# A change to a kernel

A Trainium2 kernel in raw Bass. Each change is traced through the code before it is run; then its result is given, and at the end why.

## The inputs

The reference program's inputs, by name, type and shape:

~~~text
x: float32 [8, 256, 256]
ctx_768: float32 [8, 256, 192]
g_xattn: float32 [2]
g_ffn: float32 [2]
L0_xattn_q_w: float32 [256, 256]
L0_xattn_q_b: float32 [256]
L0_xattn_kv_w: float32 [192, 512]
L0_xattn_kv_b: float32 [512]
L0_xattn_proj_w: float32 [256, 256]
L0_xattn_proj_b: float32 [256]
L0_ffn_gate_w: float32 [8, 256]
L0_ffn_correction_bias: float32 [8]
L0_ffn_Wg: float32 [8, 256, 128]
L0_ffn_Wu: float32 [8, 256, 128]
L0_ffn_Wd: float32 [8, 128, 256]
L0_ffn_Wg_s: float32 [256, 128]
L0_ffn_Wu_s: float32 [256, 128]
L0_ffn_Wd_s: float32 [128, 256]
L1_xattn_Wq: float32 [256, 256]
L1_xattn_bq: float32 [256]
L1_xattn_Wk: float32 [192, 256]
L1_xattn_bk: float32 [256]
L1_xattn_Wv: float32 [192, 256]
L1_xattn_bv: float32 [256]
L1_xattn_Wo: float32 [256, 256]
L1_xattn_bo: float32 [256]
L1_ffn_Wr: float32 [256, 8]
L1_ffn_br: float32 [8]
L1_ffn_W1: float32 [8, 256, 1024]
L1_ffn_b1: float32 [8, 1024]
L1_ffn_W2: float32 [8, 1024, 256]
L1_ffn_b2: float32 [8, 256]
~~~

## The kernel

This version passes the check below. Parts that the changes do not touch are left out, as marked.

~~~python
from collections import defaultdict, namedtuple
from contextlib import ExitStack
import concourse.bass as bass
from concourse import mybir
F32 = mybir.dt.float32
F32R = mybir.dt.float32r
I32 = mybir.dt.int32
BF16 = mybir.dt.bfloat16
U32 = mybir.dt.uint32
ALU = mybir.AluOpType
ACT = mybir.ActivationFunctionType
AX = mybir.AxisListType.X
P = 128
LOG_P = 7
NB, S, D = 8, 256, 256
CTX = 192
H, HD = 16, 16
TT = S // P
NT = NB * TT
KC = D // P
E0, I0 = 8, 128
NG, TKG, TOPK0 = 4, 2, 4
E1, H1, TOPK1 = 8, 1024, 2
JH = H1 // P
SLOTS = 256
BT = SLOTS // P
BLOCKS = NB * S * TOPK1 // SLOTS + E1 - 1
COLS = BLOCKS * BT
PICKS = TOPK1 * NT
WIDE = D + E1
# ... lines 31 to 35 left out
FULL = 96
# ... lines 37 to 40 left out
GU_AT = (6, 7, 9, 10, 12, 13, 15, 16, 18)
Y_AT = (11, 12, 13, 14, 15, 16, 17, 19, 20)
FINISH_AT, FINISH_STEP = 16 * SL + 15, 3
# ... lines 44 to 49 stand in the diff
    return u % NB
def make_plan():
    at = defaultdict(list)
# ... lines 53 to 102 left out
NORMS = [n for g in sorted(PLAN) for stage, n in PLAN[g] if stage == "stats"]
NORM_NO = {n: i for i, n in enumerate(NORMS)}
XN_NO = {n: i for i, n in enumerate(n for n in NORMS if n[0] != "finish")}
SPLITS = {}
SEMAPHORES = """const ident_ready gates_in gates_ready x_in ctx_in0 ctx_in1 attn_w_in0 attn_w_in1 wq_ready ffn0_in
router_in pad_out stack_fill value_fill ctx_turned ctxT_ready ctxT_out ctxT_in0 ctxT_in1
# ... lines 109 to 111 left out
lower_in0 lower_in1 qk2_done clip_done exp_done pv_done taken values_turned recip_done normal_done attn_turned
attnT_ready wo_done o_added x0_ready z_ready z_out
gate_turned gate_wT_ready routed0 sig_exp route_chain cw_ready gu_done tanh_done half_done h_ready y_done x_acc
# ... lines 115 to 122 stand in the diff
        return "xnT_ready", NORM_NO[n] + 1
    return {
        "gate_turn": ("gate_wT_ready", 1), "spread_nan": ("keep_ready", 1),
# ... lines 126 to 145 left out
BANK_OF = share_banks()
def build(nc, a, out):
    es = ExitStack()
    first = ExitStack()
    sem = Semaphores(*[es.enter_context(nc.semaphore(name)) for name in SEMAPHORES])
    by_name = dict(zip(SEMAPHORES, sem))
    def sb(name, shape, dt=F32):
        return es.enter_context(nc.sbuf_tensor(name, shape, dt))
    def sba(name, shape, dt=F32):
        return first.enter_context(nc.sbuf_tensor(name, shape, dt))
    qk_dram = [nc.dram_tensor(f"qk_{l}", (NB, 4, D, S), F32).ap() for l in range(2)]
    max_dram = [nc.dram_tensor(f"max_{l}", (NB, 3 * H * TT, P), F32).ap() for l in range(2)]
    ctxT_dram = nc.dram_tensor("ctx_t", (NB, 2, P, S), F32).ap()
# ... lines 159 to 165 stand in the diff
    ones = sb("ones", [P, P])
    tg = sb("tg", [P, 4])
    zero_row = sb("zero_row", [P, WIDE])
    g_raw = sb("g_raw", [P, 4])
    minus_half = sb("minus_half", [P, TT])
    before = sb("before", [P, 8, 8])
    after = sb("after", [P, 8, 8])
    keep_row = sb("keep_row", [P, 1], I32)
    mask = sb("mask", [P, NT, E1], BF16)
    picks = sb("picks", [P, TOPK1, NT, E1])
    tri = sb("tri", [P, P], BF16)
    ones_bf = sb("ones_bf", [P, P], BF16)
    steps = sb("steps", [P, E1, NB * S // SLOTS])
    block_no = sb("block_no", [P, BLOCKS, E1])
    column_row = sb("column_row", [P, COLS])
# ... lines 181 to 183 left out
    spare_row = sb("spare_row", [P, 1])
    tile_start = sb("tile_start", [P, TOPK1 * NT])
# ... lines 186 to 206 left out
    split = [(sba(f"hi{i}", [P, KC, S], F32R), sba(f"lo{i}", [P, KC, S], F32R)) for i in range(2)]
# ... lines 208 to 246 left out
    over = sb("over", [P, E1, NB * S // SLOTS])
    cum = sb("cum", [P, E1, E1])
    slots_all = sb("slots_all", [P, NT, E1])
    slots_pick = sb("slots_pick", [P, TOPK1, NT, E1])
    slot_f = sb("slot_f", [P, PICKS])
    slot_i = sb("slot_i", [P, 3, PICKS], I32)
    place_tile = sb("place_tile", [P, 2, PICKS])
    at_place = sb("at_place", [P, PICKS, P], BF16)
    in_tile = sb("in_tile", [P, PICKS, COLS])
    in_tile_no = sb("in_tile_no", [P, PICKS, 2, COLS], BF16)
    ended = sb("ended", [P, BLOCKS, E1])
    block_e = sb("block_e", [P, BLOCKS])
    block_i = sb("block_i", [P, BLOCKS], I32)
    onehot = sb("onehot", [P, BLOCKS, E1])
    onehotT = sb("onehotT", [P, BLOCKS])
# ... lines 262 to 279 stand in the diff
    z_in = (sem.z_in0, sem.z_in1, sem.z_in2, sem.z_in3)
    attn_w_in = (sem.attn_w_in0, sem.attn_w_in1)
    ATTN_W, FFN0_W = 16 * 10, 16 * 12
# ... lines 283 to 285 left out
    def x_ready(engine, kind, n):
        if kind == "query" and n < NB:
            engine.wait_ge(sem.x_in, 16 * (n + 1))
        elif kind == "query":
            engine.wait_ge(sem.x_acc, N0 * (n - NB + 1))
        elif kind == "ffn0":
            engine.wait_ge(sem.x0_ready, n + 1)
        else:
            engine.wait_ge(sem.x_final, n + 1)
    def everything_is_stored(engine):
        engine.wait_ge(sem.counted, NB)
        engine.wait_ge(sem.weights1_done, NB)
# ... lines 298 to 304 stand in the diff
        def load_x(b):
            sp.dma_start(x_tiles(b), a["x"][b].rearrange("(t p) d -> p t d", p=P)).then_inc(sem.x_in, 16)
        def load_ctx(b):
# ... lines 308 to 333 left out
        def load_experts0():
            sp.dma_start(gate_rows, a["L0_ffn_gate_w"]).then_inc(sem.ffn0_in, 16)
            sp.dma_start(corr[:, :], a["L0_ffn_correction_bias"].partition_broadcast(P)).then_inc(sem.ffn0_in, 16)
            for k in range(KC):
# ... lines 338 to 340 left out
                    sp.dma_start(t[:, k, E0, :], shared[rows, :]).then_inc(sem.ffn0_in, 16)
            sp.dma_start(w_down0[:, 0:E0, :], a["L0_ffn_Wd"].rearrange("e i d -> i e d")).then_inc(sem.ffn0_in, 16)
            sp.dma_start(w_down0[:, E0, :], a["L0_ffn_Wd_s"]).then_inc(sem.ffn0_in, 16)
# ... lines 344 to 351 stand in the diff
                sp.wait_ge(sem.ctxT_ready, u + 1)
                sp.dma_start(ctxT_dram[b, 0], ctxT[u % 2][:, 0, :]).then_inc(sem.ctxT_out, 16)
                sp.dma_start(ctxT_dram[b, 1, 0:CTX - P], ctxT[u % 2][0:CTX - P, 1, :]).then_inc(sem.ctxT_out, 16)
# ... lines 355 to 360 left out
        def store_keys(u):
            l, b = layer_of(u), batch_of(u)
            sp.wait_ge(sem.k_hi, u + 1)
            sp.dma_start(qk_dram[l][b, 2].rearrange("(k p) s -> p k s", p=P),
                         split[0][0][:, :, :].bitcast(F32)).then_inc(sem.k_out, 16)
            sp.wait_ge(sem.k_lo, u + 1)
            sp.dma_start(qk_dram[l][b, 3].rearrange("(k p) s -> p k s", p=P),
                         split[0][1][:, :, :].bitcast(F32)).then_inc(sem.k_out, 16)
        def store_queries(u):
            l, b = layer_of(u), batch_of(u)
            sp.wait_ge(sem.q_hi, u + 1)
            sp.dma_start(qk_dram[l][b, 0].rearrange("(k p) s -> p k s", p=P),
                         split[1][0][:, :, :].bitcast(F32)).then_inc(sem.q_out, 16)
            sp.wait_ge(sem.q_lo, u + 1)
            sp.dma_start(qk_dram[l][b, 1].rearrange("(k p) s -> p k s", p=P),
                         split[1][1][:, :, :].bitcast(F32)).then_inc(sem.q_out, 16)
# ... lines 377 to 471 left out
        everything_is_stored(sp)
        sp.dma_start(b1[:, :], a["L1_ffn_b1"]).then_inc(sem.biases_in, 16)
# ... lines 474 to 488 stand in the diff
            no, freed = BANK_OF[stage, n]
            if freed:
                pe.wait_ge(by_name[freed[0]], freed[1])
            return banks[no]
        def ctx(u):
# ... lines 494 to 497 left out
            for t in range(TT):
                pe.transpose(bank[:, t * P:t * P + P], ctx_tok[u % 2][:, t, 0:P], ident[:, :])
            for t in range(TT):
                tr = pe.transpose(bank[0:CTX - P, S + t * P:S + t * P + P], ctx_tok[u % 2][:, t, P:CTX], ident[:, :])
            tr.then_inc(sem.ctx_turned, 1)
        def kprod(u):
# ... lines 504 to 510 left out
            for mt in range(KC):
                for k, r in CTX_CHUNKS:
                    mm = pe.matmul(bank[:, mt * S:mt * S + S], wkv[l][0:r, k, mt * P:mt * P + P], c[0:r, k, :],
                                   start=k == 0, stop=k == 1)
            mm.then_inc(sem.k_mm, 1)
        def vprod(u):
            l, c = layer_of(u), ctxT[u % 2]
            bank = open_bank("vprod", u)
            for kt in range(2):
                for k, r in CTX_CHUNKS:
                    mm = pe.matmul(bank[:, kt * D:kt * D + D], c[0:r, k, kt * P:kt * P + P], wkv[l][0:r, k, D:2 * D],
                                   start=k == 0, stop=k == 1)
            mm.then_inc(sem.v_mm, 1)
        def vmean(u):
            bank = open_bank("vmean", u)
            pe.wait_ge(sem.v_ready, u + 1)
            for kt in range(2):
                mm = pe.matmul(bank[0:32, 0:D].rearrange("p (h d) -> p h d", d=HD), inv_s[:, :],
                               values[u % 3][:, kt, :, 0:HD], start=kt == 0, stop=kt == 1)
            mm.then_inc(sem.mean_mm, 1)
        def turn(norm):
            kind, n = norm
# ... lines 533 to 535 left out
            for k in range(KC):
                for t in range(TT):
                    o = k * S + t * P
                    tr = pe.transpose(bank[:, o:o + P], src[:, t, k * P:k * P + P], ident[:, :])
            tr.then_inc(sem.turned, 1)
        def qprod(u):
            l, no = layer_of(u), NORM_NO["query", u]
            bank = open_bank("qprod", u)
            pe.wait_ge(sem.xnT_ready, no + 1)
            for mt in range(KC):
                for k in range(KC):
                    mm = pe.matmul(bank[:, mt * S:mt * S + S], wq[l][:, k, mt * P:mt * P + P], xnT[no % 3][:, k, :],
                                   start=k == 0, stop=k == 1)
            mm.then_inc(sem.q_mm, 1)
        def scores_by_query(u, h):
# ... lines 551 to 556 left out
            for t in range(TT):
                mm = pe.matmul(banks[i % 2][:, t * S:t * S + S], sq[0:FULL, h, t * P:t * P + P], sk[0:FULL, h, :],
                               start=True, stop=True)
            mm.then_inc(sem.qk1_done, 1)
        def shift_turn(u):
            bank = open_bank("shift_turn", u)
            pe.wait_ge(sem.shift_ready, 2 * (u + 1))
            pe.transpose(bank[0:3 * H * TT, 0:P], shift[:, :, :].rearrange("p j r -> p (j r)"),
                         ident[:, :]).then_inc(sem.shift_turned, 1)
        def scores_by_key(u, h):
# ... lines 567 to 573 left out
            for kt in range(2):
                mm = pe.matmul(banks[2 + i % 2][:, kt * S:kt * S + S], sk[:, h, kt * P:kt * P + P], sq[:, h, :],
                               start=True, stop=True)
            mm.then_inc(sem.qk2_done, 1)
        def weigh_values(u, h):
            i, c, half = H * u + h, h % 4, (h // 4) % 2
# ... lines 580 to 584 left out
            for kt in range(2):
                mm = pe.matmul(banks[4][32 * c:32 * c + 32, half * S:half * S + S], values[u % 3][:, kt, h, :],
                               probs[i % 3][:, kt, :], start=kt == 0, stop=kt == 1)
            mm.then_inc(sem.pv_done, 1)
        def turn_values(p):
            bank = open_bank("turn_values", p)
            pe.wait_ge(sem.taken, p + 1)
            for t in range(TT):
                for c in range(2):
                    o = (t * 2 + c) * P
                    tr = pe.transpose(bank[:, o:o + P], weighted[:, c, t * P:t * P + P], ident[:, :])
            tr.then_inc(sem.values_turned, 1)
        def attn_turn(u):
            bank = open_bank("attn_turn", u)
            pe.wait_ge(sem.normal_done, 2 * u + 2)
            for k in range(KC):
                for t in range(TT):
                    o = k * S + t * P
                    tr = pe.transpose(bank[:, o:o + P], attn[:, t, k * P:k * P + P], ident[:, :])
            tr.then_inc(sem.attn_turned, 1)
        def project(u):
            bank = open_bank("project", u)
            pe.wait_ge(sem.attnT_ready, u + 1)
            for t in range(TT):
                for k in range(KC):
                    mm = pe.matmul(bank[:, t * D:t * D + D], attnT[:, k, t * P:t * P + P], wo[layer_of(u)][:, k, :],
                                   start=k == 0, stop=k == 1)
            mm.then_inc(sem.wo_done, 1)
        def gate_turn(_):
            bank = open_bank("gate_turn", 0)
            pe.wait_ge(sem.ffn0_in, FFN0_W)
            for k in range(KC):
                tr = pe.transpose(bank[:, k * E0:k * E0 + E0], gate_rows[:, k * P:k * P + P], ident[0:E0, 0:E0])
            tr.then_inc(sem.gate_turned, 1)
        def route0(b):
            no = NORM_NO["ffn0", b]
            bank = open_bank("route0", b)
            pe.wait_ge(sem.gate_wT_ready, 1)
            pe.wait_ge(sem.xnT_ready, no + 1)
            for t in range(TT):
                for k in range(KC):
                    mm = pe.matmul(bank[:, t * E0:t * E0 + E0], xnT[no % 3][:, k, t * P:t * P + P], gate_wT[:, k, :],
                                   start=k == 0, stop=k == 1)
            mm.then_inc(sem.routed0, 1)
        def gate_up(i):
            b, n = divmod(i, N0)
            e, no = (n - 1 if n else E0), NORM_NO["ffn0", b]
            bank = open_bank("gate_up", i)
            pe.wait_ge(sem.xnT_ready, no + 1)
            for half, w in enumerate((w_gate0, w_up0)):
                for k in range(KC):
                    mm = pe.matmul(bank[:, half * S:half * S + S], w[:, k, e, :], xnT[no % 3][:, k, :],
                                   start=k == 0, stop=k == 1)
            mm.then_inc(sem.gu_done, 1)
        def down0(i):
# ... lines 640 to 643 left out
            for t in range(TT):
                mm = pe.matmul(bank[:, t * D:t * D + D], hidden0[i % 3][:, t * P:t * P + P], w_down0[:, e, :],
                               start=True, stop=True)
            mm.then_inc(sem.y_done, 1)
# ... lines 648 to 651 left out
        def mean_turn(_):
            bank = open_bank("mean_turn", 0)
            pe.wait_ge(sem.mean_in, 16)
            for k in range(KC):
                tr = pe.transpose(bank[:, k * NB:k * NB + NB], vm_in[:, k * P:k * P + P], ident[0:NB, 0:NB])
            tr.then_inc(sem.vm_turned, 1)
        def mean_project(_):
            bank = open_bank("mean_project", 0)
            pe.wait_ge(sem.vmT_ready, 1)
            for k in range(KC):
                mm = pe.matmul(bank[0:NB, 0:D], vmT[:, k, :], wo[1][:, k, :], start=k == 0, stop=k == 1)
            mm.then_inc(sem.alt_mm, 1)
        def logits1(b):
            no = NORM_NO["finish", b]
            bank = open_bank("logits1", b)
            pe.wait_ge(sem.router_in, 32)
            pe.wait_ge(sem.xnT_ready, no + 1)
            for t in range(TT):
                for k in range(KC):
                    mm = pe.matmul(bank[:, t * E1:t * E1 + E1], xnT[no % 3][:, k, t * P:t * P + P], wr[:, k, :],
                                   start=k == 0, stop=k == 1)
            mm.then_inc(sem.logits_mm, 1)
        def count1(b):
# ... lines 675 to 678 left out
            for t in range(TT * b, TT * b + TT):
# ... lines 680 to 682 left out
                if later:
                    pe.matmul(counts[:, (t + 1) * E1:NT * E1].rearrange("p (t e) -> p t e", e=E1), ones_bf[:, :],
                              mask[:, t:t + 1, :].broadcast_to([P, later, E1]), start=False, stop=False,
                              skip_group_check=True)
                mm = pe.matmul(counts[:, NT * E1:NT * E1 + E1], ones_bf[:, :], mask[:, t, :],
                               start=False, stop=t == NT - 1, skip_group_check=True)
            mm.then_inc(sem.counted, 1)
# ... lines 690 to 708 left out
        for j in range(JH):
            mm = pe.matmul(banks[7][:, j * BLOCKS:j * BLOCKS + BLOCKS], b1[:, j * P:j * P + P], onehotT[0:E1, :],
                           start=True, stop=True)
        mm.then_inc(sem.b1_mm, 1)
        pe.wait_ge(sem.tile_no_a, 1)
        pe.wait_ge(sem.tile_no_b, 1)
        for i in range(PICKS):
            if i % (PICKS // 4) == 0:
                pe.wait_ge(sem.at_place_ready, i // (PICKS // 4) + 1)
            mm = pe.matmul(banks[6][:, 0:2 * COLS], at_place[:, i, :], in_tile_no[:, i, :, :].rearrange("p a b -> p (a b)"),
                           start=i == 0, stop=i == PICKS - 1)
# ... lines 720 to 776 stand in the diff
            if layer_of(u):
                return
# ... lines 779 to 783 left out
            ac.activation(ctxT[u % 2][:, 0, :], bank[:, 0:S], ACT.Copy)
            ac.activation(ctxT[u % 2][0:CTX - P, 1, :], bank[0:CTX - P, S:2 * S], ACT.Copy).then_inc(sem.ctxT_ready, 1)
# ... lines 786 to 818 left out
        def vmean(u):
# ... lines 820 to 823 left out
            ac.activation(vmean_row[0:1, :], banks[BANK_OF["vmean", u][0]][0:1, 0:D], ACT.Copy).then_inc(
# ... lines 825 to 827 left out
        def turn(norm):
            no = NORM_NO[norm]
            if no >= 3:
                kind, n = NORMS[no - 3]
# ... lines 832 to 837 left out
            ac.wait_ge(sem.turned, no + 1)
            ac.activation(xnT[no % 3][:, :, :].rearrange("p k s -> p (k s)"), banks[BANK_OF["turn", norm][0]][:, :],
                          ACT.Copy).then_inc(sem.xnT_ready, 1)
        def shift_turn(u):
# ... lines 842 to 844 left out
            ac.activation(shiftT[:, :], banks[BANK_OF["shift_turn", u][0]][0:3 * H * TT, 0:P], ACT.Copy).then_inc(
# ... lines 846 to 857 left out
        def take(p):
# ... lines 859 to 861 left out
            ac.activation(weighted[:, :, :].rearrange("p g s -> p (g s)"), banks[4][:, :], ACT.Copy).then_inc(
                sem.taken, 1)
        def attn_turn(u):
# ... lines 865 to 867 left out
            ac.activation(attnT[:, :, :].rearrange("p k s -> p (k s)"), banks[BANK_OF["attn_turn", u][0]][:, :],
                          ACT.Copy).then_inc(sem.attnT_ready, 1)
        def gate_turn(_):
            ac.wait_ge(sem.gate_turned, 1)
            ac.activation(gate_wT[:, :, :].rearrange("p k e -> p (k e)"), banks[BANK_OF["gate_turn", 0][0]][:, 0:KC * E0],
                          ACT.Copy).then_inc(sem.gate_wT_ready, 1)
# ... lines 874 to 885 left out
        def mean_turn(_):
            ac.wait_ge(sem.vm_turned, 1)
            ac.activation(vmT[:, :, :].rearrange("p k b -> p (k b)"), banks[BANK_OF["mean_turn", 0][0]][:, 0:KC * NB],
                          ACT.Copy).then_inc(sem.vmT_ready, 1)
# ... lines 890 to 898 left out
        for g in range(SLOTS_IN_ALL):
            s, k = divmod(g, SL)
            if 2 <= s < UNITS + 2 and E_AT <= k < E_AT + H:
                exponentials(s - 2, k - E_AT)
            for stage, n in PLAN[g - 1]:
# ... lines 904 to 959 stand in the diff
        def link(op):
            links[0] += 1
# ... lines 962 to 964 left out
        def stats(norm):
            no = NORM_NO[norm]
            s, m, _ = norm_small[no % 3]
            x_ready(dv, *norm)
            b = norm[1] % NB
            if no >= 3:
                dv.wait_ge(sem.norm_done, no - 2)
# ... lines 972 to 974 left out
            dv.wait_ge(sem.stats_done, no + 1)
# ... lines 976 to 978 left out
        def normal(norm):
            kind, n = norm
            no = NORM_NO[norm]
# ... lines 982 to 993 left out
            dv.wait_ge(sem.rstd, no + 1)
# ... lines 995 to 1014 left out
        def vprod(u):
# ... lines 1016 to 1021 left out
            dv.tensor_tensor(values[u % 3][:, :, :, 0:HD], bank[:, :].rearrange("p (k h d) -> p k h d", k=2, d=HD),
                             vb[layer_of(u)][:, :].rearrange("p (h d) -> p h d", d=HD).unsqueeze(1)
                             .broadcast_to([P, 2, H, HD]), ALU.add).then_inc(sem.v_ready, 1)
# ... lines 1025 to 1031 left out
        def shifts(u):
# ... lines 1033 to 1040 left out
            dv.tensor_scalar(shift[:, 2, :], flat, -1.0, -CLAMP, ALU.mult, ALU.add).then_inc(sem.shift_ready, 1)
            dv.wait_ge(sem.shift_chain, u + 1 + (batch_of(u) + 1 if layer_of(u) else 0))
            dv.scalar_tensor_tensor(shift[:, 1, :].bitcast(F32R), flat, -1.0, shift[:, 0, :], ALU.mult,
                                    ALU.subtract).then_inc(sem.shift_ready, 1)
# ... lines 1045 to 1055 left out
        def turn_values(p):
            u, pair = divmod(p, 2)
# ... lines 1058 to 1150 left out
        def down0(i):
# ... lines 1152 to 1160 left out
            for t in range(TT):
                xt = x[:, TT * b + t, :]
# ... lines 1163 to 1189 left out
        def logits1(b):
# ... lines 1191 to 1210 left out
            dv.tensor_tensor(r1[:, 2, :, :], r1[:, 2, :, :], r1[:, 7, :, 0:1].broadcast_to([P, TT, E1]),
                             ALU.subtract).then_inc(sem.soft_ready, 1)
        def weights1(b):
# ... lines 1214 to 1223 left out
            dv.tensor_tensor(wide_rows[b % 4][:, :, D:WIDE], r1[:, 4, :, :], mask[:, tiles, :], ALU.mult).then_inc(
# ... lines 1225 to 1259 left out
        def table(op):
            chain[0] += 1
            op.then_inc(sem.table_chain, 1)
        def tabled():
            dv.wait_ge(sem.table_chain, chain[0])
# ... lines 1265 to 1293 left out
        dv.tensor_tensor(in_tile[:, :, :], place_tile[:, 1, :].unsqueeze(2).broadcast_to([P, PICKS, COLS]),
                         column_row[:, :].unsqueeze(1).broadcast_to([P, PICKS, COLS]), ALU.is_equal).then_inc(
# ... lines 1296 to 1301 left out
        table(dv.tensor_scalar(block_e[:, :], block_e[:, :], E1 - 1.0, None, ALU.min))
        tabled()
        dv.tensor_copy(block_i[:, :], block_e[:, :]).then_inc(sem.block_ready, 1)
        dv.tensor_scalar(onehotT[:, :], block_e[:, :], part_no[:, 0:1], None, ALU.is_equal).then_inc(sem.onehotT_ready, 1)
        table(dv.tensor_tensor(onehot[:, :, :], expert_row[:, :].unsqueeze(1).broadcast_to([P, BLOCKS, E1]),
                               block_e[:, :].unsqueeze(2).broadcast_to([P, BLOCKS, E1]), ALU.is_equal))
        quarter = PICKS // 4
        for q in range(4):
            part = slice(q * quarter, (q + 1) * quarter)
            dv.tensor_tensor(at_place[:, part, :], place_tile[:, 0, part].unsqueeze(2).broadcast_to([P, quarter, P]),
                             place_row[:, :].unsqueeze(1).broadcast_to([P, quarter, P]), ALU.is_equal).then_inc(
                sem.at_place_ready, 1)
        dv.wait_ge(sem.tokens_mm, 1)
        table(dv.tensor_scalar(tok[:, 0, :], banks[6][:, COLS:2 * COLS], 0.0, spare_row[:, 0:1], ALU.is_equal, ALU.mult))
        table(dv.tensor_copy(tok[:, 1, :], banks[6][:, 0:COLS]))
# ... lines 1317 to 1373 stand in the diff
        def made_const(op):
            made[0] += 1
            op.then_inc(sem.ident_ready, 1)
            po.wait_ge(sem.ident_ready, made[0])
        def triangle(t, size, pattern, multiplier):
            made_const(po.memset(t, 1.0))
            made_const(po.affine_select(out=t, in_=t, compare_op=ALU.is_gt, fill=0.0, base=0, pattern=pattern,
                                        channel_multiplier=multiplier))
        made_const(po.memset(ident[:, :], 0.0))
        made_const(po.affine_select(out=ident[:, :], in_=ident[:, :], compare_op=ALU.not_equal, fill=1.0, base=0,
                                    pattern=[[-1, P]], channel_multiplier=1))
        made_const(po.memset(ones_bf[:, :], 1.0))
        made_const(po.memset(ones[:, :], 1.0))
        made_const(po.memset(zero_row[:, :], 0.0))
        made_const(po.memset(minus_half[:, :], -0.5))
        made_const(po.memset(inv_s[:, :], 1.0 / S))
# ... lines 1390 to 1392 left out
        for t, pattern, base, by_partition in (
            (steps[:, :, :], [[0, E1], [SLOTS, NB * S // SLOTS]], 0, 0),
            (block_no[:, :, :], [[1, BLOCKS], [0, E1]], 0, 0),
            (column_row[:, :], [[1, COLS]], 0, 0),
# ... lines 1397 to 1404 stand in the diff
                allow_small_or_imprecise_dtypes=True).then_inc(sem.const, 1)
        roots = [0]
        def chained(op):
            roots[0] += 1
            op.then_inc(sem.rstd_chain, 1)
            po.wait_ge(sem.rstd_chain, roots[0])
        def stats(norm):
            no = NORM_NO[norm]
            _, m, r = norm_small[no % 3]
            if no >= 3:
                po.wait_ge(sem.norm_done, no - 2)
            po.wait_ge(sem.moments, no + 1)
            chained(po.tensor_scalar(r[:, 0, :], m[:, :, 1], EPS, None, ALU.add))
            chained(po.tensor_tensor(r[:, 1, :], r[:, 0, :], minus_half[:, :], ALU.pow))
            chained(po.tensor_tensor(r[:, 2, :], r[:, 1, :], r[:, 1, :], ALU.mult))
            chained(po.tensor_tensor(r[:, 2, :], r[:, 2, :], r[:, 0, :], ALU.mult))
            chained(po.tensor_scalar(r[:, 2, :], r[:, 2, :], -0.5, 1.5, ALU.mult, ALU.add))
            po.tensor_tensor(r[:, 3, :], r[:, 1, :], r[:, 2, :], ALU.mult).then_inc(sem.rstd, 1)
        def pick_z(b):
            po.wait_ge(sem.x_acc, N0 * (b + 1))
            po.wait_ge(sem.z_picked, b + 1)
            po.tensor_tensor(x_tiles(b), x_tiles(b), z_rows[b % 4], ALU.add).then_inc(sem.x_final, 1)
# ... lines 1427 to 1432 left out
        everything_is_stored(po)
        po.wait_ge(sem.in_tile_ready, 1)
        po.tensor_tensor(in_tile_no[:, :, 0, :], in_tile[:, :, :], tile_start[:, :].unsqueeze(2).broadcast_to(
# ... lines 1436 to 1461 stand in the diff
    import concourse.bacc as bacc
    from concourse.bass_utils import run_bass_kernel_spmd
    nc = bacc.Bacc("TRN2", target_bir_lowering=False, num_devices=1)
    arrays, aps = {}, {}
    for name, value in inputs.items():
# ... lines 1467 to 1473 stand in the diff
~~~

## The check

Each version is built for the chip and then run in the instruction-level simulator with its race detector on. The run must end, and the outputs must be finite and agree with the reference within bounds. A version can fail by a data race, a semaphore race, a deadlock, NaN or inf, wrong values, a read of memory that it has not written, or a refusal by the build. The simulator fills memory that was never written with NaN and refuses most reads of bytes that still belong to an earlier tile.

## Change 1, to the kernel above

~~~diff
--- before.py
+++ after.py
@@ -44,6 +44,7 @@
 LAST_FINISH = 18 * SL + 4
 N0 = E0 + 1
 CTX_CHUNKS = ((0, P), (1, CTX - P))
+NROWS = TOPK1 * NB * S
 def layer_of(u):
     return u // NB
 def batch_of(u):
@@ -115,8 +116,8 @@
 flag_ready flag_mm keep_ready mean_in vm_turned vmT_ready alt_mm zalt_ready zalt_chain zalt_out
 z_in0 z_in1 z_in2 z_in3 z_picked x_final x_out logits_mm logits_ready mask_ready soft_ready exp1_done counted
 weights1_done rows_out biases_in table_chain in_tile_ready tile_no_a tile_no_b block_ready onehotT_ready b1_mm b1_ready
-at_place_ready tokens_mm tokens_ready w_in0 w_in1 w1_hi w1_lo w2_hi w2_lo rows_in0 rows_in1 rows_in2 xs_turned
-xs_hi xs_lo own_chain own_ready up_mm relu_done h_hi h_lo down_mm y_ready added""".split()
+at_place_ready tokens_mm tokens_ready w1_in0 w1_in1 w1_in2 w2_in rows_in0 rows_in1 rows_in2 rows_in3 xs_turned
+xsT_ready own_chain own_ready up_mm relu_done down_mm y_ready added0 added1 added2 combined""".split()
 Semaphores = namedtuple("Semaphores", SEMAPHORES)
 def bank_release(stage, n):
     if stage == "turn":
@@ -159,7 +160,7 @@
     z_dram = nc.dram_tensor("z_rows", (NB, S, D), F32).ap()
     vmean_dram = nc.dram_tensor("vmean", (NB, D), F32).ap()
     zalt_dram = nc.dram_tensor("zalt_rows", (NB, D), F32).ap()
-    xn1_dram = nc.dram_tensor("rows1", (NB * S + P, WIDE), F32).ap()
+    xn1_dram = nc.dram_tensor("rows1", (NB * S, WIDE), F32).ap()
     banks = [es.enter_context(nc.psum_tensor(f"bank{i}", [P, 512], F32)) for i in range(8)]
     x = sb("x", [P, NT, D])
     ident = sb("ident", [P, P])
@@ -262,18 +263,17 @@
     b1_all = sb("b1_all", [P, JH, BLOCKS])
     tok = sb("tok", [P, 3, COLS])
     token_i = sb("token_i", [P, COLS], I32)
-    w1_raw = [sb(f"w1_{i}", [P, KC, H1]) for i in range(2)]
-    w2_raw = [sb(f"w2_{i}", [P, JH, D]) for i in range(2)]
-    w1_split = [(sb(f"w1_hi{i}", [P, KC, H1], F32R), sb(f"w1_lo{i}", [P, KC, H1], F32R)) for i in range(2)]
-    w2_split = [(sb(f"w2_hi{i}", [P, JH, D], F32R), sb(f"w2_lo{i}", [P, JH, D], F32R)) for i in range(2)]
-    xs_in = [sb(f"xs_in{i}", [P, BT, WIDE]) for i in range(3)]
-    xs_split = [(sb(f"xs_hi{i}", [P, KC, SLOTS], F32R), sb(f"xs_lo{i}", [P, KC, SLOTS], F32R)) for i in range(3)]
-    hidden1 = [(sb(f"h_hi{i}", [P, JH, SLOTS], F32R), sb(f"h_lo{i}", [P, JH, SLOTS], F32R)) for i in range(2)]
+    place_i = sb("place_i", [P, COLS], I32)
+    w1 = [sb(f"w1_{i}", [P, KC, H1]) for i in range(3)]
+    w2 = sb("w2", [P, E1, JH, D])
+    xs_in = [sb(f"xs_in{i}", [P, BT, WIDE]) for i in range(4)]
+    xsT = [sb(f"xsT{i}", [P, KC, SLOTS]) for i in range(3)]
+    hidden1 = [sb(f"hidden1_{i}", [P, JH, SLOTS]) for i in range(2)]
     own = [sb(f"own{i}", [P, 2, BT, E1]) for i in range(4)]
-    relu = [x[:, TT * i:TT * i + TT, :] for i in range(4)]
-    ysb = [x[:, TT * i:TT * i + TT, :] for i in range(6, 8)]
-    xs_in_sem = (sem.rows_in0, sem.rows_in1, sem.rows_in2)
-    w_in_sem = (sem.w_in0, sem.w_in1)
+    ysb = [x[:, TT * i:TT * i + TT, :] for i in range(3)]
+    rows_in = (sem.rows_in0, sem.rows_in1, sem.rows_in2, sem.rows_in3)
+    w1_in = (sem.w1_in0, sem.w1_in1, sem.w1_in2)
+    added = (sem.added0, sem.added1, sem.added2)
     k_in, q_in = (sem.k_in0, sem.k_in1), (sem.q_in0, sem.q_in1)
     ctx_in, ctxT_in = (sem.ctx_in0, sem.ctx_in1), (sem.ctxT_in0, sem.ctxT_in1)
     lower_in = (sem.lower_in0, sem.lower_in1)
@@ -298,7 +298,7 @@
         engine.wait_ge(sem.exp1_done, NB)
         engine.wait_ge(sem.rows_out, 16 * NB)
         engine.wait_ge(sem.x_out, 16 * NB)
-        engine.wait_ge(sem.pad_out, 32)
+        engine.wait_ge(sem.pad_out, 16)
     block = es.enter_context(nc.Block())
     @block.sync
     def _(sp):
@@ -344,8 +344,8 @@
         def load_router():
             sp.dma_start(wr[:, :, :], a["L1_ffn_Wr"].rearrange("(k p) e -> p k e", p=P)).then_inc(sem.router_in, 16)
             sp.dma_start(br[:, :], a["L1_ffn_br"].partition_broadcast(P)).then_inc(sem.router_in, 16)
-            sp.dma_start(xn1_dram[NB * S:NB * S + P, :], zero_row[:, :]).then_inc(sem.pad_out, 16)
-            sp.dma_start(out[NB * S:NB * S + P, :], zero_row[:, 0:D]).then_inc(sem.pad_out, 16)
+            sp.dma_start(out[NB * S:NROWS + P, :].rearrange("(t p) d -> p t d", p=P),
+                         zero_row[:, 0:D].unsqueeze(1).broadcast_to([P, NT + 1, D])).then_inc(sem.pad_out, 16)
         def context(u):
             b = batch_of(u)
             if layer_of(u) == 0:
@@ -474,15 +474,12 @@
         sp.dma_start(b2[:, :], a["L1_ffn_b2"]).then_inc(sem.biases_in, 16)
         for i in range(BLOCKS):
             sp.wait_ge(sem.block_ready, 1)
-            if i >= 2:
-                sp.wait_ge(sem.w1_lo, i - 1)
-                sp.wait_ge(sem.w2_lo, i - 1)
+            if i >= 3:
+                sp.wait_ge(sem.up_mm, 4 * (i - 2))
             no = sp.value_load(block_i[0:1, i:i + 1], min_val=0, max_val=E1 - 1)
-            sp.dma_start(w1_raw[i % 2][:, :, :], a["L1_ffn_W1"][bass.ds(no, 1)].rearrange("e (k p) n -> p (e k) n", p=P)
-                         ).then_inc(w_in_sem[i % 2], 16)
-            sp.dma_start(w2_raw[i % 2][:, :, :], a["L1_ffn_W2"][bass.ds(no, 1)].rearrange("e (j p) n -> p (e j) n", p=P)
-                         ).then_inc(w_in_sem[i % 2], 16)
-        sp.wait_ge(sem.added, 16 * COLS)
+            sp.dma_start(w1[i % 3][:, :, :], a["L1_ffn_W1"][bass.ds(no, 1)].rearrange("e (k p) n -> p (e k) n", p=P)
+                         ).then_inc(w1_in[i % 3], 16)
+        sp.wait_ge(sem.combined, 16)
     @block.tensor
     def _(pe):
         def open_bank(stage, n):
@@ -720,57 +717,56 @@
         mm.then_inc(sem.tokens_mm, 1)
         def turn_rows(i):
             if i >= 2:
-                pe.wait_ge(sem.xs_lo, i - 1)
-            pe.wait_ge(xs_in_sem[i % 3], 32 * (i // 3 + 1))
+                pe.wait_ge(sem.xsT_ready, i - 1)
+            pe.wait_ge(rows_in[i % 4], 32 * (i // 4 + 1))
             for k in range(KC):
                 for t in range(BT):
                     o = k * SLOTS + t * P
-                    tr = pe.transpose(banks[4 + i % 2][:, o:o + P], xs_in[i % 3][:, t, k * P:k * P + P], ident[:, :])
+                    tr = pe.transpose(banks[4 + i % 2][:, o:o + P], xs_in[i % 4][:, t, k * P:k * P + P], ident[:, :])
             tr.then_inc(sem.xs_turned, 1)
         def up(i):
-            (h1, l1), (xh, xl) = w1_split[i % 2], xs_split[i % 3]
-            pe.wait_ge(sem.xs_lo, i + 1)
-            pe.wait_ge(sem.w1_lo, i + 1)
+            pe.wait_ge(sem.xsT_ready, i + 1)
+            pe.wait_ge(w1_in[i % 3], 16 * (i // 3 + 1))
             for pair in range(JH // 2):
                 if i:
                     pe.wait_ge(sem.relu_done, 4 * (i - 1) + pair + 1)
                 elif pair == 0:
-                    pe.wait_ge(sem.table_chain, 3)
+                    pe.wait_ge(sem.tokens_ready, 1)
                 for half in range(2):
                     j = 2 * pair + half
-                    products = [(wt, xt, k) for k in range(KC) for wt, xt in ((h1, xh), (h1, xl), (l1, xh))]
-                    for n, (wt, xt, k) in enumerate(products):
-                        mm = pe.matmul(banks[pair][:, half * SLOTS:half * SLOTS + SLOTS], wt[:, k, j * P:j * P + P],
-                                       xt[:, k, :], start=n == 0, stop=n == len(products) - 1)
+                    for k in range(KC):
+                        mm = pe.matmul(banks[pair][:, half * SLOTS:half * SLOTS + SLOTS], w1[i % 3][:, k, j * P:j * P + P],
+                                       xsT[i % 3][:, k, :], start=k == 0, stop=k == 1)
                 mm.then_inc(sem.up_mm, 1)
-        def down(i):
-            (hh, hl), (h2, l2), bank = hidden1[i % 2], w2_split[i % 2], banks[6 + i % 2]
+        def down(i, no):
+            bank = banks[6 + i % 2]
             if i >= 2:
                 pe.wait_ge(sem.y_ready, i - 1)
             else:
                 pe.wait_ge(sem.b1_ready, 1)
-                pe.wait_ge(sem.tokens_ready, 1)
             for t in range(BT):
                 pe.matmul(bank[:, t * D:t * D + D], onehotT[0:E1, i:i + 1].broadcast_to([E1, P]), b2[:, :],
                           start=t == 0, stop=False, skip_group_check=True)
-            pe.wait_ge(sem.w2_lo, i + 1)
+            if i == 0:
+                pe.wait_ge(sem.w2_in, 16 * E1)
             for j in range(JH):
                 if j % 2 == 0:
-                    pe.wait_ge(sem.h_lo, 4 * i + j // 2 + 1)
+                    pe.wait_ge(sem.relu_done, 4 * i + j // 2 + 1)
                 for t in range(BT):
-                    for n, (ht, wt) in enumerate(((hh, h2), (hh, l2), (hl, h2))):
-                        mm = pe.matmul(bank[:, t * D:t * D + D], ht[:, j, t * P:t * P + P], wt[:, j, :],
-                                       start=False, stop=j == JH - 1 and n == 2, skip_group_check=True)
+                    mm = pe.matmul(bank[:, t * D:t * D + D], hidden1[i % 2][:, j, t * P:t * P + P],
+                                   w2[:, bass.ds(no, 1), j, :].rearrange("p e d -> p (e d)"),
+                                   start=False, stop=j == JH - 1, skip_group_check=True)
             mm.then_inc(sem.down_mm, 1)
         turn_rows(0)
         turn_rows(1)
         up(0)
         for i in range(BLOCKS):
+            no = pe.value_load(block_i[0:1, i:i + 1], min_val=0, max_val=E1 - 1)
             if i + 2 < BLOCKS:
                 turn_rows(i + 2)
             if i + 1 < BLOCKS:
                 up(i + 1)
-            down(i)
+            down(i, no)
     @block.scalar
     def _(ac):
         def ctx(u):
@@ -904,56 +900,37 @@
                 if stage in stages:
                     stages[stage](n)
         everything_is_stored(ac)
+        for e in range(E1):
+            ac.dma_start(w2[:, e, :, :], a["L1_ffn_W2"][e].rearrange("(j p) n -> p j n", p=P)).then_inc(sem.w2_in, 16)
         ac.wait_ge(sem.in_tile_ready, 1)
         ac.activation(in_tile_no[:, :, 1, :], in_tile[:, :, :], ACT.Copy, scale=row_no[:, 0:1]).then_inc(sem.tile_no_b, 1)
         ac.wait_ge(sem.b1_mm, 1)
         ac.activation(b1_all[:, :, :].rearrange("p j b -> p (j b)"), banks[7][:, 0:JH * BLOCKS], ACT.Copy).then_inc(
             sem.b1_ready, 1)
-        def split_w1(i):
-            if i >= 2:
-                ac.wait_ge(sem.up_mm, 4 * (i - 1))
-            ac.wait_ge(w_in_sem[i % 2], 32 * (i // 2 + 1))
-            ac.activation(w1_split[i % 2][0][:, :, :], w1_raw[i % 2][:, :, :], ACT.Copy).then_inc(sem.w1_hi, 1)
-        def split_w2(i):
-            if i >= 2:
-                ac.wait_ge(sem.down_mm, i - 1)
-            ac.wait_ge(w_in_sem[i % 2], 32 * (i // 2 + 1))
-            ac.activation(w2_split[i % 2][0][:, :, :], w2_raw[i % 2][:, :, :], ACT.Copy).then_inc(sem.w2_hi, 1)
-        def split_rows(i):
+        def take_rows(i):
             if i >= 3:
                 ac.wait_ge(sem.up_mm, 4 * (i - 2))
             ac.wait_ge(sem.xs_turned, i + 1)
-            ac.activation(xs_split[i % 3][0][:, :, :].rearrange("p k s -> p (k s)"), banks[4 + i % 2][:, :],
-                          ACT.Copy).then_inc(sem.xs_hi, 1)
+            ac.activation(xsT[i % 3][:, :, :].rearrange("p k s -> p (k s)"), banks[4 + i % 2][:, :],
+                          ACT.Copy).then_inc(sem.xsT_ready, 1)
         def hidden(i):
-            hh = hidden1[i % 2][0]
             if i >= 2:
                 ac.wait_ge(sem.down_mm, i - 1)
             if i == 0:
                 ac.wait_ge(sem.b1_ready, 1)
             for pair in range(JH // 2):
-                n = 4 * i + pair
-                if n >= 4:
-                    ac.wait_ge(sem.h_lo, n - 3)
-                ac.wait_ge(sem.up_mm, n + 1)
+                ac.wait_ge(sem.up_mm, 4 * i + pair + 1)
                 for half in range(2):
-                    op = ac.activation(relu[pair][:, half, :], banks[pair][:, half * SLOTS:half * SLOTS + SLOTS], ACT.Relu,
+                    op = ac.activation(hidden1[i % 2][:, 2 * pair + half, :],
+                                       banks[pair][:, half * SLOTS:half * SLOTS + SLOTS], ACT.Relu,
                                        bias=b1_all[:, 2 * pair + half, i:i + 1])
                 op.then_inc(sem.relu_done, 1)
-                ac.wait_ge(sem.relu_done, n + 1)
-                ac.activation(hh[:, 2 * pair:2 * pair + 2, :], relu[pair], ACT.Copy).then_inc(sem.h_hi, 1)
-        split_w1(0)
-        split_rows(0)
-        split_w2(0)
-        split_rows(1)
-        split_w1(1)
+        take_rows(0)
+        take_rows(1)
         for i in range(BLOCKS):
             hidden(i)
-            if i + 1 < BLOCKS:
-                split_w2(i + 1)
             if i + 2 < BLOCKS:
-                split_rows(i + 2)
-                split_w1(i + 2)
+                take_rows(i + 2)
     @block.vector
     def _(dv):
         links = [0]
@@ -1317,57 +1294,33 @@
         tabled()
         table(dv.scalar_tensor_tensor(tok[:, 2, :], banks[6][:, COLS:2 * COLS], -1.0, tok[:, 1, :], ALU.add, ALU.add))
         tabled()
-        dv.tensor_tensor(token_i[:, :], tok[:, 2, :], tok[:, 0, :], ALU.add).then_inc(sem.tokens_ready, 1)
-        def split_w1(i):
-            dv.wait_ge(sem.w1_hi, i + 1)
-            dv.tensor_tensor(w1_split[i % 2][1][:, :, :], w1_raw[i % 2][:, :, :],
-                             w1_split[i % 2][0][:, :, :].bitcast(F32), ALU.subtract).then_inc(sem.w1_lo, 1)
-        def split_w2(i):
-            dv.wait_ge(sem.w2_hi, i + 1)
-            dv.tensor_tensor(w2_split[i % 2][1][:, :, :], w2_raw[i % 2][:, :, :],
-                             w2_split[i % 2][0][:, :, :].bitcast(F32), ALU.subtract).then_inc(sem.w2_lo, 1)
-        def split_rows(i):
-            xh, xl = xs_split[i % 3]
-            dv.wait_ge(sem.xs_hi, i + 1)
-            dv.tensor_tensor(xl[:, :, :].rearrange("p k s -> p (k s)"), banks[4 + i % 2][:, :],
-                             xh[:, :, :].rearrange("p k s -> p (k s)").bitcast(F32), ALU.subtract).then_inc(sem.xs_lo, 1)
+        table(dv.tensor_tensor(place_i[:, :], tok[:, 2, :], tok[:, 0, :], ALU.add))
+        tabled()
+        dv.tensor_scalar(token_i[:, :], place_i[:, :], NB * S - 1, None, ALU.bitwise_and).then_inc(sem.tokens_ready, 1)
+        def own_weights(i):
             if i >= 4:
                 dv.wait_ge(sem.y_ready, i - 3)
-            dv.tensor_tensor(own[i % 4][:, 0, :, :], xs_in[i % 3][:, :, D:WIDE],
+            dv.wait_ge(rows_in[i % 4], 32 * (i // 4 + 1))
+            dv.tensor_tensor(own[i % 4][:, 0, :, :], xs_in[i % 4][:, :, D:WIDE],
                              onehot[:, i:i + 1, :].broadcast_to([P, BT, E1]), ALU.mult).then_inc(sem.own_chain, 1)
             dv.wait_ge(sem.own_chain, i + 1)
             dv.tensor_reduce(own[i % 4][:, 1, :, 0], own[i % 4][:, 0, :, :], AX, ALU.add).then_inc(sem.own_ready, 1)
-        def hidden(i):
-            hh, hl = hidden1[i % 2]
-            for pair in range(JH // 2):
-                dv.wait_ge(sem.h_hi, 4 * i + pair + 1)
-                dv.tensor_tensor(hl[:, 2 * pair:2 * pair + 2, :], relu[pair], hh[:, 2 * pair:2 * pair + 2, :].bitcast(F32),
-                                 ALU.subtract).then_inc(sem.h_lo, 1)
         def weigh(i):
             dv.wait_ge(sem.own_ready, i + 1)
-            if i >= 2:
-                dv.wait_ge(sem.added, 16 * BT * (i - 1))
+            if i >= 3:
+                dv.wait_ge(added[i % 3], 16 * BT * (i // 3))
             dv.wait_ge(sem.down_mm, i + 1)
             for t in range(BT):
-                op = dv.tensor_scalar(ysb[i % 2][:, t, :], banks[6 + i % 2][:, t * D:t * D + D], own[i % 4][:, 1, t, 0:1], None,
+                op = dv.tensor_scalar(ysb[i % 3][:, t, :], banks[6 + i % 2][:, t * D:t * D + D], own[i % 4][:, 1, t, 0:1], None,
                                       ALU.mult)
             op.then_inc(sem.y_ready, 1)
         tabled()
-        split_w1(0)
-        split_rows(0)
-        split_w2(0)
-        split_rows(1)
-        split_w1(1)
+        own_weights(0)
+        own_weights(1)
         for i in range(BLOCKS):
-            hidden(i)
-            if i:
-                weigh(i - 1)
-            if i + 1 < BLOCKS:
-                split_w2(i + 1)
             if i + 2 < BLOCKS:
-                split_rows(i + 2)
-                split_w1(i + 2)
-        weigh(BLOCKS - 1)
+                own_weights(i + 2)
+            weigh(i)
     @block.gpsimd
     def _(po):
         made = [0]
@@ -1397,8 +1350,8 @@
             (place_row[:, :], [[1, P]], 0, 0),
             (expert_row[:, :], [[1, E1]], 0, 0),
             (part_no[:, :], [[0, 1]], 0, 1),
-            (spare_row[:, :], [[0, 1]], NB * S + 1, 1),
-            (tile_start[:, :], [[0, TOPK1], [P, NT]], 0, 0),
+            (spare_row[:, :], [[0, 1]], NROWS + 1, 1),
+            (tile_start[:, :], [[P, TOPK1 * NT]], 0, 0),
         ):
             made_const(po.iota(t, pattern, base=base, channel_multiplier=by_partition, allow_small_or_imprecise_dtypes=True))
         po.iota(row_no[:, :], [[0, 1]], base=1, channel_multiplier=1,
@@ -1436,26 +1389,28 @@
             [P, PICKS, COLS]), ALU.mult).then_inc(sem.tile_no_a, 1)
         po.wait_ge(sem.tokens_ready, 1)
         def gather(i):
-            if i >= 3:
-                po.wait_ge(sem.xs_turned, i - 2)
-                po.wait_ge(sem.own_chain, i - 2)
+            if i >= 4:
+                po.wait_ge(sem.xs_turned, i - 3)
+                po.wait_ge(sem.own_chain, i - 3)
             for t in range(BT):
-                po.indirect_dma_start(xs_in[i % 3][:, t, :], None, xn1_dram[:, :], bass.IndirectOffsetOnAxis(
-                    ap=token_i[:, BT * i + t:BT * i + t + 1].bitcast(U32), axis=0)).then_inc(xs_in_sem[i % 3], 16)
-        gather(0)
-        gather(1)
-        gather(2)
+                po.indirect_dma_start(xs_in[i % 4][:, t, :], None, xn1_dram[:, :], bass.IndirectOffsetOnAxis(
+                    ap=token_i[:, BT * i + t:BT * i + t + 1].bitcast(U32), axis=0)).then_inc(rows_in[i % 4], 16)
+        for i in range(4):
+            gather(i)
         for i in range(BLOCKS):
             po.wait_ge(sem.y_ready, i + 1)
             for t in range(BT):
                 n = BT * i + t
-                if n:
-                    po.wait_ge(sem.added, 16 * n)
                 po.indirect_dma_start(out[:, :], bass.IndirectOffsetOnAxis(
-                    ap=token_i[:, n:n + 1].bitcast(U32), axis=0), ysb[i % 2][:, t, :], None,
-                    compute_op=ALU.add).then_inc(sem.added, 16)
-            if i + 3 < BLOCKS:
-                gather(i + 3)
+                    ap=place_i[:, n:n + 1].bitcast(U32), axis=0), ysb[i % 3][:, t, :], None,
+                    compute_op=ALU.add).then_inc(added[i % 3], 16)
+            if i + 4 < BLOCKS:
+                gather(i + 4)
+        for n in range(3):
+            po.wait_ge(added[n], 16 * BT * len(range(n, BLOCKS, 3)))
+        po.dma_start(out[0:NB * S, :].rearrange("(p r) d -> p (r d)", p=P),
+                     out[NB * S:NROWS, :].rearrange("(p r) d -> p (r d)", p=P), accum_op=ALU.add,
+                     max_dma_last_dim=8192).then_inc(sem.combined, 16)
     es.close()
 def kernel(**inputs):
     import numpy as np
@@ -1467,7 +1422,7 @@
         v = np.ascontiguousarray(value)
         arrays[f"in_{name}"] = v
         aps[name] = nc.dram_tensor(f"in_{name}", v.shape, mybir.dt.from_np(v.dtype), kind="ExternalInput").ap()
-    out = nc.dram_tensor("out_x", (NB * S + P, D), F32, kind="ExternalOutput").ap()
+    out = nc.dram_tensor("out_x", (NROWS + P, D), F32, kind="ExternalOutput").ap()
     build(nc, aps, out)
     r = run_bass_kernel_spmd(nc, [arrays], core_ids=[0])
     return r.results[0]["out_x"][0:NB * S].reshape(NB, S, D)
~~~

### Trace

1. Hunks in order.
- `NROWS` = 2·8·256 = 4096.
- Semaphores: split ones go; `w1_in0..2`, `w2_in`, `rows_in3`, `xsT_ready`, `added0..2`, `combined` come.
- `xn1_dram` shrinks to 2048 rows.
- Tiles: `place_i`, `w1`×3, `w2`, `xs_in`×4, `xsT`×3, `hidden1`×2, `ysb`×3 aliasing `x`.
- `pad_out` wait 32→16; one broadcast DMA zeroes `out[2048:4224]`.
- SP: `w1[i % 3]` loads; final wait `combined`.
- PE: fp32 `turn_rows`, `up`, `down(i, no)`; new `pe.value_load(block_i)`.
- ACT: eight `w2` DMAs, `take_rows`, `hidden` writes `hidden1`.
- DVE: `place_i`, `token_i` by `bitwise_and`, `own_weights`, `weigh`.
- Pool: new iotas, gathers mod 4, scatter by `place_i`, final accumulate DMA.
- `out` grows to 4224 rows.

2. Constants. NT = 16, BLOCKS = 4096//256 + 7 = 23, COLS = 46, PICKS = 32, WIDE = 264, JH = 8.

3. Space per partition. Removed: `w1_raw` 16384, `w2_raw` 16384, splits 32768 + 32768, `xs_in` 6336, `xs_split` 12288, `hidden1` 32768 = 149696 B. Added: 184 + 24576 + 65536 + 8448 + 6144 + 16384 = 121272 B. The total falls by 28424 B.

4. Zero fill. Rows 2048..4223 are 2176 = 17·128, matching `NT + 1`. The source repeats, which the Trainium skill (DMA: Bandwidth & Descriptors) allows for a source. One DMA gives 16, equal to the new `pad_out` wait.

5. Indices. `tile_start[i]` = 128·i, and `row_no` = p + 1. A filled slot gets `tok[:,2]` = 128·i + p and `tok[:,0]` = 0, so `place_i` lies in 0..4095. Pick 0 lands in rows 0..2047, pick 1 in 2048..4095. An empty slot gets −1 + 4097 + p = 4096 + p ≤ 4223, inside `out`. `& 2047` gives the token for a filled slot and p for an empty one, both inside `xn1_dram`. `place_i` is written before `tabled()`, and Pool reads it behind `tokens_ready`.

6. Scatters in flight together. The per-scatter wait `po.wait_ge(sem.added, 16 * n)` is removed. Filled slots have distinct rows across all DMAs. Empty slots in different columns on the same partition share row 4096 + p. The 46·128 = 5888 slots hold 4096 picks, so 1792 are empty, 14 per partition on average. A partly filled or empty block then has t = 0 and t = 1 both adding into row 4096 + p, issued back to back with no wait. The same skill page states that an accumulating DMA beside another access of the same bytes needs a wait on the earlier semaphore. This is an unordered DRAM write pair, met at the first block with over 128 empty slots or at two neighbouring blocks with padding. The rows are never returned, but the accesses are unordered.

7. `pe.value_load(block_i[0:1, i:i+1])`, first met after `up(0)`. The writer is `dv.tensor_copy(block_i ...).then_inc(sem.block_ready, 1)`. PE shows no `block_ready` wait. Is it covered otherwise? `up(0)` waits on `w1_in0` ≥ 16, the DMA that SP issues after `sp.wait_ge(sem.block_ready, 1)`. The write therefore precedes PE's read through that chain.

8. `w1` slots. Load i = 3 into slot 0 waits `up_mm` ≥ 4, the end of `up(0)`. PE waits `w1_in[0]` ≥ 32 for i = 3. Load 22 (slot 1) waits `up_mm` ≥ 80, the end of `up(19)`, which follows PE's wait on the previous load in that slot. Each semaphore has one DMA in flight.

9. `rows_in`. Two DMAs per gather, waits at full multiples of 32. Gather 4 waits `xs_turned` ≥ 1 and `own_chain` ≥ 1, the two readers of slot 0, and both had waited for 32. Gather 22 waits for 19, covering block 18.

10. PSUM banks 4/5. `turn_rows(2)` waits `xsT_ready` ≥ 1, and ACT is now the only reader. For `turn_rows(0)`, PE comes through `rows_in0`, behind `tokens_ready`. Any earlier DVE read of the count bank precedes that on DVE; those lines (1265–1293) are left out. `up(0)` now waits on `tokens_ready`, later than `table_chain` ≥ 3.

11. Banks 0–3. `up(i)` pair p waits `relu_done` ≥ 4(i−1)+p+1, ACT's read of that bank. ACT waits `up_mm` ≥ 4i+p+1. `xsT[0]` for i = 3 waits `up_mm` ≥ 4, its reader. `hidden1[0]` for i = 2 waits `down_mm` ≥ 1. These close.

12. Banks 6/7. `down(0)` loses its `tokens_ready` wait, but `up(0)` holds it earlier on PE. `down(2)` waits `y_ready` ≥ 1. `start=t == 0` clears the bank's bits once; t = 1 overwrites on clear bits and later matmuls add. `w2_in` ≥ 128 is the full count of eight DMAs. The `w2` writes follow `everything_is_stored(ac)`; which tiles earlier held those bytes depends on omitted lines.

13. The `w2[:, bass.ds(no, 1), j, :]` operand is a register-offset moving operand on PE, new here. The Trainium skill does not say whether it is accepted. Registers: 23 loads on PE, as on SP. `bitwise_and` has int32 input and output, with an integer immediate, which raw-bit mode handles exactly.

14. Deadlock? PE order: `turn_rows(i+2)`, `up(i+1)`, `down(i)`. `turn_rows(4)` at i = 2 needs gather 4, issued after `y_ready` ≥ 1, which needs `down(0)`, already issued. DVE `own_weights(4)` at i = 2 needs the same gather and follows `weigh(0)`, `weigh(1)`. ACT `take_rows(i+2)` needs `turn_rows(i+2)`, issued before `up(i+1)`. No cycle forms.

15. `added`. `weigh(3)` waits `added0` ≥ 32, both scatters of block 0. Block 3's scatters follow `y_ready` ≥ 4, so no later increment can fill that count. The final waits are 256, 256, 224 for 8, 8, 7 blocks. The combine DMA reads rows 2048..4095 and adds into 0..2047 after all of them; SP waits `combined` ≥ 16. `ysb` aliases `x` tiles 0..5, written after `x_out` if DVE's `everything_is_stored` call in the omitted lines is as before.

16. Weighing. Counts, slots and banks close, and the returned values come out right. The fault shown by the printed lines is step 6: accumulating scatters into shared spare rows 4096 + p, with the serialising wait removed. By the slot count, padding repeats a partition across columns on any input. Pairs within one block and across neighbouring blocks have no order on any schedule. A build refusal of the dynamic PE operand would come earlier but is unsupported by anything printed. Forecast: the race detector flags the DRAM race on the spare rows, provided it follows indirect destinations; otherwise the version passes.

Verdict before the run: it fails with a data race (chance of passing: 45 in 100).

### Result

The version failed with a data race.

~~~text
RaceCondition: Single-core race (core 0)
READ(out_x) without proper synchronization with prior op WRITE(out_x) that updates added2 to 48, but this READ only waited on added2 >= 32. Both are SDMA packets (numbered per (queue, engine) ring, over the whole run, in the order their producers registered them): prior is packet #28 on SWDGE queue 0 (qPoolDynamic) engine 0; current is packet #29 on SWDGE queue 0 (qPoolDynamic) engine 0: same ring (engine 0), but no packet from #28 up to (not including) #29 carries DMB, and a bit on the later packet itself orders nothing before it. Remedy: DMB on the earlier packet (or one between them) if the [cut]
Prior Instruction I-14150 :  PL DMACopy out=[dt.float32@out_x_set:[[256, 4224], [1, 256]]] in=[dt.float32@x_set+1024:[[4096, 128], [1, 256]], dt.uint32@place_i_set+10:[[46, 128], [1, 1]], R[Pool_last_index_14148]] queue=qPoolDynamic mode=Copy oob_is_err=True cce_op=AluOpType.add single_packet=False ant_dge_precooked=False  update:S[added2]+=16
Current Instruction I-14153 :  PL DMACopy out=[dt.float32@out_x_set:[[256, 4224], [1, 256]]] in=[dt.float32@x_set+1280:[[4096, 128], [1, 256]], dt.uint32@place_i_set+11:[[46, 128], [1, 1]], R[Pool_last_index_14151]] queue=qPoolDynamic mode=Copy oob_is_err=True cce_op=AluOpType.add single_packet=False ant_dge_precooked=False  update:S[added2]+=16
~~~

## Trying a fix

Step 6 found it. Prior I-14150 scatters by `place_i` column 10 and current I-14153 by column 11, block 5's pair; the current waited only on added2 >= 32, not 48. Both hit spare rows. Rows of their own for every column cure all pairs and keep the scatters overlapping.

~~~diff
--- before.py
+++ after.py
@@ -183,5 +183,5 @@
     expert_row = sb("expert_row", [P, E1])
     part_no = sb("part_no", [P, 1])
-    spare_row = sb("spare_row", [P, 1])
+    spare_row = sb("spare_row", [P, COLS])
     tile_start = sb("tile_start", [P, TOPK1 * NT])
     row_no = sb("row_no", [P, 1])
@@ -345,6 +345,6 @@
             sp.dma_start(wr[:, :, :], a["L1_ffn_Wr"].rearrange("(k p) e -> p k e", p=P)).then_inc(sem.router_in, 16)
             sp.dma_start(br[:, :], a["L1_ffn_br"].partition_broadcast(P)).then_inc(sem.router_in, 16)
-            sp.dma_start(out[NB * S:NROWS + P, :].rearrange("(t p) d -> p t d", p=P),
-                         zero_row[:, 0:D].unsqueeze(1).broadcast_to([P, NT + 1, D])).then_inc(sem.pad_out, 16)
+            sp.dma_start(out[NB * S:NROWS + COLS * P, :].rearrange("(t p) d -> p t d", p=P),
+                         zero_row[:, 0:D].unsqueeze(1).broadcast_to([P, NT + COLS, D])).then_inc(sem.pad_out, 16)
         def context(u):
             b = batch_of(u)
@@ -1290,5 +1290,5 @@
                 sem.at_place_ready, 1)
         dv.wait_ge(sem.tokens_mm, 1)
-        table(dv.tensor_scalar(tok[:, 0, :], banks[6][:, COLS:2 * COLS], 0.0, spare_row[:, 0:1], ALU.is_equal, ALU.mult))
+        table(dv.scalar_tensor_tensor(tok[:, 0, :], banks[6][:, COLS:2 * COLS], 0.0, spare_row[:, :], ALU.is_equal, ALU.mult))
         table(dv.tensor_copy(tok[:, 1, :], banks[6][:, 0:COLS]))
         tabled()
@@ -1351,5 +1351,5 @@
             (expert_row[:, :], [[1, E1]], 0, 0),
             (part_no[:, :], [[0, 1]], 0, 1),
-            (spare_row[:, :], [[0, 1]], NROWS + 1, 1),
+            (spare_row[:, :], [[P, COLS]], NROWS + 1, 1),
             (tile_start[:, :], [[P, TOPK1 * NT]], 0, 0),
         ):
@@ -1423,5 +1423,5 @@
         arrays[f"in_{name}"] = v
         aps[name] = nc.dram_tensor(f"in_{name}", v.shape, mybir.dt.from_np(v.dtype), kind="ExternalInput").ap()
-    out = nc.dram_tensor("out_x", (NROWS + P, D), F32, kind="ExternalOutput").ap()
+    out = nc.dram_tensor("out_x", (NROWS + COLS * P, D), F32, kind="ExternalOutput").ap()
     build(nc, aps, out)
     r = run_bass_kernel_spmd(nc, [arrays], core_ids=[0])
~~~

An empty slot of column n now goes to row 4096 + 128n + p, at most 9983 of 9984, so no two scatters share a row. The zero fill covers 62 tiles, `NT + COLS`; `& 2047` keeps every gather inside `xn1_dram`. `spare_row` grows by 180 bytes per partition, against an unprinted peak. The final accumulate DMA has not yet been reached and may hide a second fault; a pass is still likelier. Chance of passing: 77 in 100.

The patched version passed the check.

The run confirms that unshared spare rows remove the race, and that the final accumulate DMA and returned values pass the check; the patched version was not run on a chip. It cures the fault and keeps the scatters overlapping. It gives up space: `out` grows from 4224 to 9984 rows, the zero fill from 17 to 62 tiles. A Pool wait before each scatter is another place. The message gives no row, so "Both hit spare rows" did not come from it; the passing run bears it out, since the patch changes only where empty slots go and the space for them.

## Why change 1 failed

The rule is from the Trainium skill (DMA: Bandwidth & Descriptors): an accumulating DMA reads its destination and writes it later, one queue does not order a later DMA's read or write after an earlier DMA's write, and where both touch the same bytes the later one must wait for the earlier one's semaphore. The original kernel shares spare rows too, protected by `po.wait_ge(sem.added, 16 * n)`.

On a chip (not run), additions could be lost only in rows from 4096 up, which are neither combined nor returned, so only the checker objects.

The trace in hindsight. The forecast was right, and step 6 decided it. One of its clauses is too wide: a partly filled block with a single empty slot cannot have both columns adding into one row. Its clause on two neighbouring blocks with padding holds if slots fill each block from the front, since the last slot of both is then empty; the lines that place the slots are left out. Its clause on over 128 empty slots is sound.

The first report falls on columns 10 and 11, not 0 and 1, so the detector likely follows the real indices, the condition in step 16. The run reached the race detector, so the build accepted the `bass.ds(no, 1)` operand and `bitwise_and` of step 13. Step 16's "the returned values come out right" was not shown by the failing run; the patched version's values passed. Steps 10, 12 and 15 rested on left-out lines, and step 6 assumed how padding fills a block. The trace named no second fault, and none showed in the patched version.

To carry over. When the waits between accumulating indirect scatters are removed because real rows were made unique, compute the destination of padding slots too: a spare row shared across columns is still written by DMAs that are in flight together.
